# A change to a kernel

A Trainium2 kernel in raw Bass. Each change is traced through the code before it is run; then its result is given, and at the end why.

## The inputs

From the reference program:

~~~python
kernel_name = 'mk_adaln_d1_jaxref_r8_1d4467'
~~~

The reference program's inputs, by name, type and shape:

~~~text
L0_attn_x: float32 [4, 512, 128]
L0_attn_Wq: float32 [128, 128]
L0_attn_bq: float32 [128]
L0_attn_Wk: float32 [128, 128]
L0_attn_bk: float32 [128]
L0_attn_Wv: float32 [128, 128]
L0_attn_bv: float32 [128]
L0_attn_Wmix: float32 [128, 128]
L0_attn_bmix: float32 [128]
L0_ffn_in_proj_w: float32 [4, 384, 128]
L0_ffn_in_proj_b: float32 [4, 384]
L0_ffn_out_proj_w: float32 [4, 128, 128]
L0_ffn_out_proj_b: float32 [4, 128]
L0_ffn_ln1_w: float32 [4, 128]
L0_ffn_ln1_b: float32 [4, 128]
L0_ffn_lin1_w: float32 [4, 512, 128]
L0_ffn_lin1_b: float32 [4, 512]
L0_ffn_lin2_w: float32 [4, 128, 512]
L0_ffn_lin2_b: float32 [4, 128]
L0_ffn_ln2_w: float32 [4, 128]
L0_ffn_ln2_b: float32 [4, 128]
L0_ffn_gate_w: float32 [4, 128]
L0_ffn_gate_b: float32 [4]
L0_c: float32 [4, 128]
L0_wmod: float32 [128, 768]
~~~

## The kernel

This version passes the check below. Parts that the changes do not touch are left out, as marked.

~~~python
from contextlib import ExitStack
import concourse.bass as bass
from concourse import mybir
F32 = mybir.dt.float32
BF16 = mybir.dt.bfloat16
I32 = mybir.dt.int32
ALU = mybir.AluOpType
ACT = mybir.ActivationFunctionType
AX = mybir.AxisListType
P = 128
NB, S, D = 4, 512, 128
HD = 8
T = S // P
NE, TOPK, FF = 4, 2, 512
FC = FF // P
NQ = 4
NJ = 4
PARTS = 3
KROWS = PARTS * PARTS * HD
KALL = KROWS + PARTS
VW = 16
TICKS = NQ * T
PBUF = 4
RING = 3
EPS = 1e-5
SCALE = HD ** -0.5
MASKED = -1e30
NA = NB
NU = NA + NB * TOPK
W_IN, W_POST = 3 * D + 2, D + FF + FC * D + FC + 3
DMA = 16
def kind(u):
    return "A" if u < NA else "B"
ATTN_ITEMS = [
# ... lines 35 to 37 left out
PREP_ITEMS = {
    "A": [
        (0, 1, "loadA"), (0, 2, "ln1a"), (1, 0, "ln1b"), (1, 0, "nm1"), (1, 2, "hT-"), (1, 2, "hT"),
        (3, 0, "q-"), (3, 0, "q"), (3, 2, "q2"), (3, 2, "scrq"), (4, 0, "k-"), (4, 0, "k"), (4, 2, "k2"),
        (5, 0, "v-"), (5, 0, "v"), (6, 0, "scrk"),
    ],
    "B": [
        (0, 1, "loadB"), (2, 0, "q-"), (2, 0, "q"), (2, 2, "q2"), (2, 2, "scrq"), (2, 3, "k-"),
        (2, 3, "k"), (3, 1, "k2"), (3, 1, "scrk"), (4, 0, "v-"), (4, 0, "v"),
# ... lines 47 to 52 left out
POST_ITEMS = {
# ... lines 54 to 67 left out
TENSOR_ORDER = (("T0",), ("T1", "S0", "S1", "T2", "P"), ("S2",), ("T3", "S3"))
PIECES = {"out": 4}
PV_SLOT = 1
MISC = ("off0", "off1", "off2", "off3", "hT", "q", "k", "v", "O0", "O1", "aT", "opA", "opB", "h2T",
        "gate", "x1T", "ff0", "ff1", "ff2", "ff3", "out")
class Body:
    def __init__(self, first, count, misc_base):
        self.first, self.count, self.misc_base = first, count, misc_base
        u = first
        self.steps = kind(u) if 0 <= u < NU else None
# ... lines 78 to 87 left out
        self.misc = [n for _, _, n in self.items if n in MISC]
        users = [n for _, _, n in self.items if n.rstrip("-") in MISC]
        assert all(users[i + 1] == n[:-1] for i, n in enumerate(users) if n[-1] == "-"), users
    def at(self, u):
        self.u = u
        self.misc_now = self.misc_base + (u - self.first) * len(self.misc)
        return self
    def misc_use(self, name):
        return self.misc_now + self.misc.index(name)
def bodies():
    out, base = [], 0
    for first, count in ((-1, 1), (0, 1), (1, 1), (2, 1), (3, 1), (4, 1), (5, 1), (6, NU - 7), (NU - 1, 1), (NU, 1)):
        out.append(Body(first, count, base))
        base += count * len(out[-1].misc)
    return out
def walk(eng, slot_step, item, pv_step):
    def emit(b):
        for tick in range(TICKS):
            for slot in range(NJ):
                slot_step(b, tick, slot)
                if slot == PV_SLOT:
                    pv_step(b, tick)
                for t, c, name in b.items:
                    if (t, c) == (tick, slot):
                        item(b, name)
# ... lines 113 to 118 left out
def adaln_kernel(nc, x, w_attn, cols_attn, row_attn, w_exp, rows_exp, gate_wT, gate_b, cT, wmod, out):
    ctx = ExitStack()
    with ctx:
        def sb(name, shape, dt=F32):
            return ctx.enter_context(nc.sbuf_tensor(name, shape, dt))
        def pb(name, shape, dt=F32):
            return ctx.enter_context(nc.psum_tensor(name, shape, dt))
        def sem(name):
            return ctx.enter_context(nc.semaphore(name))
        kstk = sb("kstk", [P, NQ * NJ, S], BF16)
        qstk = sb("qstk", [P, NQ * NJ, S], BF16)
# ... lines 130 to 135 left out
        q_f = sb("q_f", [P, S])
        k_f = sb("k_f", [P, S])
        q_r = sb("q_r", [P, S])
        k_r = sb("k_r", [P, S])
        q_parts = sb("q_parts", [P, PARTS, S], BF16)
        k_parts = sb("k_parts", [P, PARTS, S], BF16)
        row_max = sb("row_max", [P, 2, T, NJ])
        max_r = sb("max_r", [P, 2, T, NJ])
        max_parts = sb("max_parts", [P, 2, T, PARTS, NJ], BF16)
        off_rows = sb("off_rows", [PARTS * NJ, 2, S], BF16)
# ... lines 146 to 189 left out
        before = sb("before", [P, NE, NE])
# ... lines 191 to 214 left out
        zeros = sb("zeros", [P, P])
        ones_row = sb("ones_row", [P, D])
        id_f = sb("id_f", [P, P])
        id_b = sb("id_b", [P, P], BF16)
        mask_q = sb("mask_q", [P, P], BF16)
        mask_k = sb("mask_k", [P, P], BF16)
        neg = sb("neg", [P, P], BF16)
        st_ps = pb("st_ps", [P, RING, S])
        s_ps = pb("s_ps", [P, RING, S])
        pv_ps = pb("pv_ps", [P, S])
        misc = pb("misc", [P, S])
        misc_b = misc[:, :].bitcast(BF16)
        misc_t = misc[:, :].rearrange("p (t d) -> p t d", t=T)
        stk_shape = [NQ * NJ, PARTS, PARTS, HD, S]
        q_dram = nc.dram_tensor("q_scratch", stk_shape, BF16).ap()
        k_dram = nc.dram_tensor("k_scratch", stk_shape, BF16).ap()
        mod_dram = nc.dram_tensor("mod_scratch", [NB, 6 * D], F32).ap()
        h2_dram = nc.dram_tensor("h2_scratch", [NB, S, D], F32).ap()
        h2T_dram = nc.dram_tensor("h2T_scratch", [NB, P, S], F32).ap()
        def hidden_bank(b, c):
            if b.steps:
                return misc[:, :]
            return st_ps[:, c, :] if c < RING else s_ps[:, c - RING, :]
        def tokens(a):
            return a.rearrange("(t p) d -> p t d", p=P)
        q_rows = q_dram.rearrange("(gp j sub) a i d n -> gp sub (a i d) j n", gp=2, j=NJ)
        k_rows = k_dram.rearrange("(gp j sub) a i d n -> gp sub (a i d) j n", gp=2, j=NJ)
# ... lines 242 to 245 left out
        setup_chain = sem("setup_chain")
        setup_pool = sem("setup_pool")
# ... lines 248 to 256 left out
        max_done = sem("max_done")
        parts_ready = sem("parts_ready")
        parts_chain = sem("parts_chain")
        off_in = [sem(f"off{g}_in") for g in range(NQ)]
# ... lines 261 to 263 left out
        misc_free = sem("misc_free")
# ... lines 265 to 272 left out
        rest_ready = {n: sem(f"{n}_rest_ready") for n in "qk"}
        part_ready = {n: sem(f"{n}_part_ready") for n in "qk"}
        split = {n: sem(f"{n}_split") for n in "qk"}
        scr_out = sem("scr_out")
        stk_in = [sem(f"stk{g}_in") for g in range(NQ)]
# ... lines 278 to 296 left out
        a_out = sem("a_out")
# ... lines 298 to 300 left out
        LOADS = {"pa": 1, "pb": 2, "qa": 2, "qb": 4, "a_out": 3, "const": 5, "scr": 2 * PARTS * PARTS}
        block = ctx.enter_context(nc.Block())
        def wait(eng, s, value, bare=False):
            if isinstance(value, int):
                if value > 0:
                    eng.wait_ge(s, value)
                return
            if bare or eng.engine == nc.sync.engine:
                value = eng.to_reg(value)
                true_since_setup, n = {nc.sync.engine: (mod_out, DMA), nc.gpsimd.engine: (consts_made, 1),
                                       nc.vector.engine: (silu_exp, 1)}[eng.engine]
                eng.wait_ge(true_since_setup, n)
            eng.wait_ge(s, value)
        def over_tiles(row):
            return row.unsqueeze(1).to_broadcast([P, T, D])
        class Chain:
            def __init__(self, eng, s, per, unit):
                self.eng, self.s, self.per, self.base, self.n = eng, s, per, unit * per, 0
            def link(self, ins, bare_next=False):
                self.n += 1
                ins.then_inc(self.s, 1)
                wait(self.eng, self.s, self.base + self.n, bare_next)
            def end(self):
                assert self.n == self.per, (self.n, self.per)
        @block.sync
        def _(sp):
# ... lines 327 to 334 left out
            def store_modulation():
                sp.wait_ge(mod_made, 1)
                sp.dma_start(mod_dram, mod4[:, :, :].rearrange("b m d -> b (m d)")).then_inc(mod_out, DMA)
            def slot_step(b, tick, slot):
                pass
            def pv_step(b, tick):
                pass
            def load_stack(v, g):
                wait(sp, st_full, (v - 1) * NJ * TICKS + NJ * T * (g + 1))
                wait(sp, s_full, (v - 1) * NJ * TICKS + NJ * T * (g + 1))
                for dst, src in ((qstk, q_rows), (kstk, k_rows)):
                    sp.dma_start(dst[0:KROWS, NJ * g:NJ * g + NJ, :], src[g // 2, g % 2]).then_inc(stk_in[g], DMA)
            def load_off(b, v, g, name):
                wait(sp, misc_free, b.misc_use(name) + 1)
                sp.dma_start(qstk[KROWS:KALL, NJ * g:NJ * g + NJ, :], off_rows[:, g % 2, :]).then_inc(off_in[g], DMA)
            def part_made(b, name, i):
                if i == 0:
                    wait(sp, misc_free, b.misc_use(name) + 1)
                else:
                    wait(sp, (part_ready if i == 1 else split)[name], b.u + 2)
            def item(b, name):
# ... lines 356 to 371 left out
                elif name == "loadB":
                    w = u + 1 - NA
                    wait(sp, sel_ready, w // TOPK + 1)
                    wait(sp, a_out, (w // TOPK + 1) * LOADS["a_out"] * DMA)
                    e = sp.value_load(nsel[0:1, bass.ds(w, 1)], min_val=0, max_val=NE - 1)
                    wait(sp, vpad_ready, (w + NA) * NQ - 1)
                    sp.dma_start(h_T[:, :], h2T_dram[w // TOPK]).then_inc(pb_in, DMA)
                    sp.dma_start(w_in[:, :], w_exp[e, :, 0:W_IN]).then_inc(pb_in, DMA)
                elif name == "scrq":
                    v = u + 1
                    for g in range(NQ):
                        wait(sp, stk_in[g], v * 2 * DMA)
                    for i in range(PARTS):
                        part_made(b, "q", i)
                        for a in range(PARTS):
                            sp.dma_start(q_dram[:, a, i], q_parts[:, i, :]).then_inc(scr_out, DMA)
                    if b.first < 0:
                        store_modulation()
                elif name == "scrk":
                    v = u + 1
                    for a in range(PARTS):
                        part_made(b, "k", a)
                        for i in range(PARTS):
                            sp.dma_start(k_dram[:, a, i], k_parts[:, a, :]).then_inc(scr_out, DMA)
                    wait(sp, scr_out, (v + 1) * LOADS["scr"] * DMA)
                elif name == "loadPA":
                    v = u - 1
# ... lines 399 to 420 left out
                elif name == "h2T":
# ... lines 422 to 426 left out
                    wait(sp, h2_ready, v + 1)
                    sp.dma_start(tokens(h2_dram[v]), h2[:, :, :]).then_inc(a_out, DMA)
                elif name == "nm4":
                    w = u - 1 - NA
# ... lines 431 to 435 left out
        def _(pool):
            chain = Chain(pool, setup_pool, 7, 0)
# ... lines 438 to 440 left out
            chain.link(nc.gpsimd.affine_select(out=id_f[:, :], in_=id_f[:, :], compare_op=ALU.not_equal, fill=1.0,
                                               base=0, pattern=[[-1, P]], channel_multiplier=1))
            chain.link(nc.gpsimd.tensor_copy(id_b[:, :], id_f[:, :]))
            chain.link(nc.gpsimd.affine_select(out=neg[:, :], in_=zeros[:, :], compare_op=ALU.is_ge, fill=MASKED,
                                               base=0, pattern=[[-1, P]], channel_multiplier=1))
            chain.link(nc.gpsimd.tensor_copy(mask_q[:, :], neg[:, :]))
            chain.link(nc.gpsimd.affine_select(out=mask_k[:, :], in_=zeros[:, :], compare_op=ALU.is_ge, fill=MASKED,
                                               base=0, pattern=[[1, P]], channel_multiplier=-1))
            chain.end()
            nc.gpsimd.memset(minus_half[:, :], -0.5).then_inc(consts_made, 1)
            pool.wait_ge(consts_made, 1)
            def slot_step(b, tick, slot):
                pass
            def pv_step(b, tick):
                pass
            pool_tt = nc.gpsimd.tensor_tensor
            def power(i, unit):
                pool.wait_ge(var_ready[i], unit + 1)
                nc.gpsimd.tensor_tensor(rstd0[:, i, :], var_e[:, i, :], minus_half[:, :], ALU.pow)\
                  .then_inc(pow_ready[i], 1)
            def place_v(v, g):
                gp, sub = g // 2, g % 2
                wait(pool, pv_done, (v - 1) * TICKS + T * (g + 1), bare=True)
                nc.gpsimd.tensor_copy(
                    vpad[:, :, g, :, sub * VW:sub * VW + HD],
                    v_sb[:, :, :].rearrange("p k (gp j sub d) -> p k gp j sub d", gp=2, j=NJ, sub=2)[:, :, gp, :, sub, :],
                ).then_inc(vpad_ready, 1)
            def item(b, name):
# ... lines 469 to 477 left out
                elif name in ("q", "k"):
                    full, rest, parts = (q_f, q_r, q_parts) if name == "q" else (k_f, k_r, k_parts)
                    wait(pool, misc_free, b.misc_use(name) + 1)
                    pool_tt(rest[:, :], full[:, :], parts[:, 0, :], ALU.subtract).then_inc(rest_ready[name], 1)
                elif name in ("q2", "k2"):
                    rest, parts = (q_r, q_parts) if name == "q2" else (k_r, k_parts)
                    wait(pool, part_ready[name[0]], u + 2)
                    pool_tt(parts[:, 2, :], rest[:, :], parts[:, 1, :], ALU.subtract).then_inc(split[name[0]], 1)
                elif name == "preA":
                    pool.wait_ge(qa_in, u * LOADS["qa"] * DMA)
                    c = Chain(pool, pre_chain, 1, u - 1)
                    c.link(pool_tt(row_t[:, :], row_a[:, :], mod_post[:, 0, :], ALU.mult))
                    pool_tt(x_pre[:, :, :], x_post[:, :, :], over_tiles(row_t[:, :]), ALU.add).then_inc(pre_ready["A"], 1)
                elif name == "nm2":
                    n = u - 1
                    wait(pool, a_out, n * LOADS["a_out"] * DMA)
                    c = Chain(pool, h2_chain, 2, n)
                    c.link(pool_tt(row_w[:, :], mod_post[:, 2, :], ones_row[:, :], ALU.add))
# ... lines 496 to 531 left out
        def _(act):
            act.wait_ge(cmod_in, 2 * DMA)
            nc.scalar.activation(c_e[:, :], c_T[:, :], ACT.Exp, scale=-1.0).then_inc(silu_exp, 1)
            def slot_step(b, tick, slot):
                if not b.steps:
                    return
                n = b.u * NJ * TICKS + NJ * tick + slot
                key = tick % T
                lo = key * P if b.steps == "A" else 0
                act.wait_ge(st_full, n + 1)
                if slot == 0:
                    wait(act, pv_done, b.u * TICKS + tick - (PBUF - 1))
                nc.scalar.activation(probs[:, tick % PBUF, slot, lo:S], st_ps[:, (NJ * tick + slot) % RING, lo:S],
                                     ACT.Exp, scale=SCALE).then_inc(exp_done, 1)
            def pv_step(b, tick):
                gp = {8: 0, 0: 1}.get(tick)
                if gp is None or (gp == 0 and not b.steps) or (gp == 1 and not b.post):
                    return
                unit = b.u if gp == 0 else b.u - 1
                act.wait_ge(pv_done, unit * TICKS + 8 * (gp + 1))
                nc.scalar.activation(att_u[:, gp, :], pv_ps[:, :], ACT.Copy).then_inc(ev_done, 1)
            def normalise(i, unit, dst, src):
                act.wait_ge(rstd_ready[i], unit + 1)
                for t in range(T):
                    ins = nc.scalar.activation(dst[:, t, :], src[:, t, :], ACT.Identity, bias=shift[:, i, t:t + 1],
                                               scale=rstd[:, i, t:t + 1])
                ins.then_inc(norm_ready[i], 1)
            def copy_off(b, v, g, name):
                act.wait_ge(misc_full, b.misc_use(name) + 1)
                wait(act, off_in[(g - 2) % NQ], (v + (g >= 2)) * DMA)
                nc.scalar.activation(off_rows[:, g % 2, :], misc_b[0:PARTS * NJ, 0:S], ACT.Copy).then_inc(misc_free, 1)
            def item(b, name):
# ... lines 564 to 579 left out
                elif name == "hT":
                    act.wait_ge(misc_full, b.misc_use(name) + 1)
                    ca, sa = mod_cols[:, 1, bass.ds(u + 1, 1)], mod_cols[:, 0, bass.ds(u + 1, 1)]
                    nc.scalar.activation(h_T[:, :], misc[:, :], ACT.Identity, bias=sa, scale=ca).then_inc(misc_free, 1)
                elif name in ("q", "k"):
                    act.wait_ge(misc_full, b.misc_use(name) + 1)
                    col = 0 if name == "q" else 1
                    bias = cols_a[:, col:col + 1] if b.prep == "A" else w_in[:, 3 * D + col:3 * D + col + 1]
                    full, parts = (q_f, q_parts) if name == "q" else (k_f, k_parts)
                    nc.scalar.activation(full[:, :], misc[:, :], ACT.Identity, bias=bias)
                    wait(act, scr_out, (u + 1) * LOADS["scr"] * DMA)
                    nc.scalar.activation(parts[:, 0, :], misc[:, :], ACT.Identity, bias=bias).then_inc(misc_free, 1)
                elif name in ("q2", "k2"):
                    rest, parts = (q_r, q_parts) if name == "q2" else (k_r, k_parts)
                    act.wait_ge(rest_ready[name[0]], u + 2)
                    nc.scalar.activation(parts[:, 1, :], rest[:, :], ACT.Copy).then_inc(part_ready[name[0]], 1)
                elif name == "v":
                    act.wait_ge(misc_full, b.misc_use(name) + 1)
                    wait(act, vpad_ready, (u + 1) * NQ)
                    nc.scalar.activation(v_sb[:, :, :], misc_t, ACT.Copy).then_inc(misc_free, 1)
                elif name == "aT":
                    act.wait_ge(misc_full, b.misc_use(name) + 1)
                    if b.post == "B":
                        act.wait_ge(wp_in, (u - NA) * DMA)
                    bias = cols_a[:, 2:3] if b.post == "A" else w_post[:, W_POST - 3:W_POST - 2]
                    nc.scalar.activation(attn_T[:, :], misc[:, :], ACT.Identity, bias=bias).then_inc(misc_free, 1)
# ... lines 606 to 626 left out
        def _(pe):
            pe.wait_ge(silu_made, 1)
            for m in range(6):
                ins = nc.tensor.matmul(misc[:, m * NB:(m + 1) * NB], w_mod[:, m * D:(m + 1) * D], c_s[:, :],
                                       start=True, stop=True)
            ins.then_inc(mod_mm, 1)
            for i in range(2):
                w = 3 * D
                nc.tensor.matmul(s_ps[0:NB, i, 0:w], c_s[:, :], w_mod[:, i * w:(i + 1) * w], start=True, stop=True)\
                  .then_inc(mod_mm, 1)
            pe.wait_ge(consts_made, 1)
            pe.wait_ge(consts_in, LOADS["const"] * DMA)
            pe.wait_ge(cols_made, 1)
            def score_tile(b, tick, c):
                knd, v = (b.steps, b.u) if tick < 8 else (b.prep, b.u + 1)
                if not knd:
                    return
                g = 2 + tick // T if tick < 8 else (tick - 8) // T
                t = tick % T
                n = b.u * NJ * TICKS + NJ * 8 + NJ * tick + c
                if t == 0 and c == 0:
                    if b.first < 0 and g == 0:
                        pe.wait_ge(mod_made, 1)
                        pe.wait_ge(ones_made, 1)
                    pe.wait_ge(stk_in[g], (v + 1) * 2 * DMA)
                i = NJ * tick + c
                wait(pe, max_done, n - (RING - 1 if i else 0))
                bank = s_ps[:, i % RING, :]
                h = NJ * g + c
                keys = (t + 1) * P if knd == "A" else S
                ins = nc.tensor.matmul(bank[:, 0:keys], qstk[0:KROWS, h, t * P:(t + 1) * P], kstk[0:KROWS, h, 0:keys],
                                       start=True, stop=(knd == "B"))
                if knd == "A":
                    ins = nc.tensor.matmul(bank[:, t * P:keys], id_b[:, :], mask_q[:, :], start=False, stop=True)
                ins.then_inc(s_full, 1)
            def key_scores(b, tick, j):
                if b.steps:
                    g, key = tick // T, tick % T
                    if key == 0 and j == 0:
                        pe.wait_ge(off_in[g], (b.u + 1) * DMA)
                    i = NJ * tick + j
                    wait(pe, exp_done, b.u * NJ * TICKS + i - (RING - 1 if i else 0))
                    lo = key * P if b.steps == "A" else 0
                    h = NJ * g + j
                    ins = nc.tensor.matmul(st_ps[:, i % RING, lo:S], kstk[0:KALL, h, key * P:(key + 1) * P],
                                           qstk[0:KALL, h, lo:S], start=True, stop=(b.steps == "B"))
                    if b.steps == "A":
                        ins = nc.tensor.matmul(st_ps[:, i % RING, lo:lo + P], id_b[:, :], mask_k[:, :], start=False, stop=True)
                    ins.then_inc(st_full, 1)
            def slot_step(b, tick, slot):
                for op in TENSOR_ORDER[slot]:
                    if op == "P":
                        attention_product(b, tick)
                    else:
                        {"T": key_scores, "S": score_tile}[op[0]](b, tick, int(op[1]))
            def pv_step(b, tick):
                pass
            def attention_product(b, tick):
# ... lines 685 to 694 left out
                for j in range(NJ):
                    ins = nc.tensor.matmul(pv_ps[32 * j:32 * j + 32, lo:S], vpad[:, key, g, j, :],
                                           probs[:, s % PBUF, j, lo:S], start=(key == 0 and g % 2 == 0),
                                           stop=(key == T - 1 and g % 2 == 1), tile_position=(0, 32 * j))
                ins.then_inc(pv_done, 1)
            def turn_off(b, v, g, name):
                pe.wait_ge(parts_ready, v * NQ + g + 1)
                wait(pe, misc_free, b.misc_use(name))
                for t in range(T):
                    ins = nc.tensor.transpose(misc_b[0:PARTS * NJ, t * P:(t + 1) * P],
                                              max_parts[:, g % 2, t, :, :].rearrange("p i j -> p (i j)"), id_b[:, :])
                ins.then_inc(misc_full, 1)
            def in_misc(b, name, columns, piece, bank=misc[:, :], free=None):
                what = name.rstrip("-")
                pieces, left = PIECES.get(what, 2), len(name) - len(what)
                if left == pieces - 1:
                    wait(pe, misc_free, b.misc_use(free) + 1 if free else b.misc_use(what))
                n = S // columns // pieces
                for t in range((pieces - 1 - left) * n, (pieces - left) * n):
                    ins = piece(t, bank[:, t * columns:(t + 1) * columns])
                if left == 0:
                    ins.then_inc(misc_full, 1)
            def turn(src):
                return lambda t, dst: nc.tensor.transpose(dst, src[:, t, :], id_f[:, :])
            def turn_att(i):
                def piece(t, dst):
                    tile, gp = 2 * i + t // 2, t % 2
                    return nc.tensor.transpose(dst, att_u[:, gp, tile * P:(tile + 1) * P], id_f[:, :])
                return piece
            def to_features(w, src):
                def piece(t, dst):
                    return nc.tensor.matmul(dst, w, src[:, t * S // 2:(t + 1) * S // 2], start=True, stop=True)
                return piece
            def to_tokens(src, w):
                return lambda t, dst: nc.tensor.matmul(dst, src[:, t * P:(t + 1) * P], w, start=True, stop=True)
            def second_product(t, dst):
                for c in range(FC):
                    i = D + FF + c * D
                    ins = nc.tensor.matmul(dst, hid[:, c, t * P:(t + 1) * P], w_post[:, i:i + D],
                                           start=(c == 0), stop=(c == FC - 1))
                return ins
            def item(b, name):
                u = b.u
                w_qkv = w_a if b.prep == "A" else w_in
                what, first = name.rstrip("-"), name[-1] == "-"
                if what == "off0":
                    turn_off(b, u + 1, 0, name)
                elif what in ("off1", "off2", "off3"):
                    turn_off(b, u, int(name[3]), name)
                elif what == "hT":
                    if first:
                        pe.wait_ge(norm_ready[0], u + 2)
                    in_misc(b, name, P, turn(x_n))
                elif what in ("q", "k"):
                    if b.prep == "B" and name == "q-":
                        pe.wait_ge(pb_in, (u + 2 - NA) * LOADS["pb"] * DMA)
                    i = 0 if what == "q" else D
                    in_misc(b, name, S // 2, to_features(w_qkv[:, i:i + D], h_T))
                elif what == "v":
                    in_misc(b, name, P, to_tokens(h_T, w_qkv[:, 2 * D:3 * D]))
                elif what in ("O0", "O1"):
                    if first:
                        pe.wait_ge(ev_done, 2 * u)
                    in_misc(b, name, P, turn_att(int(what[1])))
                elif what == "aT":
                    in_misc(b, name, P, turn(attn))
                elif what == "opA":
                    in_misc(b, name, P, to_tokens(attn_T, w_a[:, 3 * D:4 * D]))
                elif what == "opB":
                    if first:
                        pe.wait_ge(wp_in, (u - NA) * DMA)
                    in_misc(b, name, P, to_tokens(attn_T, w_post[:, 0:D]))
                elif what == "h2T":
                    if first:
                        pe.wait_ge(norm_ready[1], u)
                    in_misc(b, name, P, turn(h2_n))
                elif what == "gate":
                    pe.wait_ge(hsum_ready, u)
                    wait(pe, misc_free, b.misc_use(name))
                    nc.tensor.matmul(misc[:, 0:NE], h_sum_b[:, :], gw[:, :], start=True, stop=True).then_inc(misc_full, 1)
                elif what == "x1T":
                    if first:
                        pe.wait_ge(norm_ready[2], u - NA)
                    in_misc(b, name, P, turn(x1_n))
                elif what in ("ff0", "ff1", "ff2", "ff3"):
                    i = D + int(what[2]) * P
                    in_misc(b, name, S // 2, to_features(w_post[:, i:i + P], x1_T), hidden_bank(b, int(what[2])),
                            None if b.steps else "x1T")
                elif what == "out":
                    in_misc(b, name, P, second_product)
            walk(pe, slot_step, item, pv_step)
        @block.vector
        def _(dve):
            v = nc.vector
            chain = Chain(dve, setup_chain, 22, 0)
            dve.wait_ge(silu_exp, 1)
            chain.link(v.tensor_scalar(c_e[:, :], c_e[:, :], 1.0, None, ALU.add))
            chain.link(v.reciprocal(c_s[:, :], c_e[:, :]))
            v.tensor_tensor(c_s[:, :], c_s[:, :], c_T[:, :], ALU.mult).then_inc(silu_made, 1)
            dve.wait_ge(mod_mm, 1)
            chain.link(v.tensor_copy(mod_cols[:, :, :].rearrange("p m b -> p (m b)"), misc[:, 0:6 * NB]))
            v.tensor_scalar(mod_cols[:, 1:5:3, :], mod_cols[:, 1:5:3, :], 1.0, None, ALU.add).then_inc(cols_made, 1)
            def setup_rest():
                dve.wait_ge(mod_mm, 3)
# ... lines 799 to 806 left out
                chain.link(v.tensor_scalar(mod_s[:, :, :], mod_s[:, :, :], -1.0, None, ALU.add))
                v.tensor_tensor(g_mod, mod_s[:, :, :], mod_a[:, :, :], ALU.mult).then_inc(mod_made, 1)
                chain.link(v.memset(kstk[64:96, :, :], 1.0))
                chain.link(v.memset(vpad[:, :, :, :, :], 0.0))
# ... lines 811 to 820 left out
            def ln_stats(chain, i, src):
                for t in range(T):
                    ins = v.bn_stats(stats[:, i, t, :], src[:, t, :])
                chain.link(ins, bare_next=True)
                for t in range(T):
                    ins = v.bn_aggr(mv[:, i, t, :], stats[:, i, t, :])
                chain.link(ins)
                v.tensor_scalar(var_e[:, i, :], mv[:, i, :, 1], EPS, None, ALU.add).then_inc(var_ready[i], 1)
            def ln_end(chain, i, unit):
                dve.wait_ge(pow_ready[i], unit + 1)
                a, c = newton[:, i, 0, :], newton[:, i, 1, :]
                chain.link(v.tensor_tensor(a, rstd0[:, i, :], rstd0[:, i, :], ALU.mult))
                chain.link(v.tensor_tensor(c, a, var_e[:, i, :], ALU.mult))
                chain.link(v.tensor_scalar(a, c, -0.5, 1.5, ALU.mult, ALU.add))
                chain.link(v.tensor_tensor(rstd[:, i, :], a, rstd0[:, i, :], ALU.mult))
                chain.end()
                v.scalar_tensor_tensor(out=shift[:, i, :], in0=mv[:, i, :, 0], scalar=-1.0, in1=rstd[:, i, :],
                                       op0=ALU.mult, op1=ALU.mult).then_inc(rstd_ready[i], 1)
            def slot_step(b, tick, c):
                knd, unit = (b.steps, b.u) if tick < 8 else (b.prep, b.u + 1)
                if not knd:
                    return
                g = 2 + tick // T if tick < 8 else (tick - 8) // T
                t = tick % T
                keys = (t + 1) * P if knd == "A" else S
                n = b.u * NJ * TICKS + NJ * 8 + NJ * tick + c
                dve.wait_ge(s_full, n + 1)
                v.tensor_reduce(row_max[:, g % 2, t, c:c + 1], s_ps[:, (NJ * tick + c) % RING, 0:keys], AX.X, ALU.max)\
                 .then_inc(max_done, 1)
            def split_max(unit, g, n):
                q = g % 2
                dve.wait_ge(max_done, n)
                chain = Chain(dve, parts_chain, 3, unit * NQ + g)
                chain.link(v.tensor_scalar(max_parts[:, q, :, 0, :], row_max[:, q, :, :], -1.0, None, ALU.mult))
                chain.link(v.scalar_tensor_tensor(out=max_r[:, q, :, :], in0=row_max[:, q, :, :], scalar=-1.0,
                                                  in1=max_parts[:, q, :, 0, :], op0=ALU.mult, op1=ALU.subtract))
                chain.link(v.tensor_copy(max_parts[:, q, :, 1, :], max_r[:, q, :, :]))
                chain.end()
                v.tensor_tensor(max_parts[:, q, :, 2, :], max_r[:, q, :, :], max_parts[:, q, :, 1, :], ALU.subtract)\
                 .then_inc(parts_ready, 1)
            def pv_step(b, tick):
                pass
# ... lines 863 to 953 left out
def kernel(**inputs):
# ... lines 955 to 983 left out
    args = [nc.dram_tensor(k, v.shape, _mybir.dt.from_np(v.dtype), kind="ExternalInput").ap() for k, v in arrays.items()]
    args.append(nc.dram_tensor("out_x", arrays["in_x"].shape, _mybir.dt.float32, kind="ExternalOutput").ap())
# ... lines 986 to 989 left out
~~~

## The check

Each version is built for the chip and then run in the instruction-level simulator with its race detector on. The run must end, and the outputs must be finite and agree with the reference within bounds. A version can fail by a data race, a semaphore race, a deadlock, NaN or inf, wrong values, a read of memory that it has not written, or a refusal by the build. The simulator fills memory that was never written with NaN and refuses most reads of bytes that still belong to an earlier tile.

## Change 1, to the kernel above

~~~diff
--- before.py
+++ after.py
@@ -2,6 +2,7 @@
 import concourse.bass as bass
 from concourse import mybir
 F32 = mybir.dt.float32
+F32R = mybir.dt.float32r
 BF16 = mybir.dt.bfloat16
 I32 = mybir.dt.int32
 ALU = mybir.AluOpType
@@ -15,9 +16,12 @@
 FC = FF // P
 NQ = 4
 NJ = 4
-PARTS = 3
-KROWS = PARTS * PARTS * HD
+PARTS = 2
+HALF = 64
+PROD = PARTS * PARTS * HD
+KROWS = PROD + 1
 KALL = KROWS + PARTS
+SLOTS = NQ * NJ // 2
 VW = 16
 TICKS = NQ * T
 PBUF = 4
@@ -38,12 +42,12 @@
 PREP_ITEMS = {
     "A": [
         (0, 1, "loadA"), (0, 2, "ln1a"), (1, 0, "ln1b"), (1, 0, "nm1"), (1, 2, "hT-"), (1, 2, "hT"),
-        (3, 0, "q-"), (3, 0, "q"), (3, 2, "q2"), (3, 2, "scrq"), (4, 0, "k-"), (4, 0, "k"), (4, 2, "k2"),
+        (3, 0, "q-"), (3, 0, "q"), (3, 2, "scrq"), (4, 0, "k-"), (4, 0, "k"),
         (5, 0, "v-"), (5, 0, "v"), (6, 0, "scrk"),
     ],
     "B": [
-        (0, 1, "loadB"), (2, 0, "q-"), (2, 0, "q"), (2, 2, "q2"), (2, 2, "scrq"), (2, 3, "k-"),
-        (2, 3, "k"), (3, 1, "k2"), (3, 1, "scrk"), (4, 0, "v-"), (4, 0, "v"),
+        (0, 1, "loadB"), (2, 0, "q-"), (2, 0, "q"), (2, 2, "scrq"), (2, 3, "k-"),
+        (2, 3, "k"), (3, 1, "scrk"), (4, 0, "v-"), (4, 0, "v"),
     ],
     "all": [
         (6, 0, "stk0"), (8, 2, "vp0"), (9, 2, "stk1"), (10, 1, "vp1"), (12, 2, "mx0"), (12, 2, "stk2"),
@@ -65,7 +69,8 @@
         (12, 1, "ln4"), (12, 3, "nm4"),
     ],
 }
-TENSOR_ORDER = (("T0",), ("T1", "S0", "S1", "T2", "P"), ("S2",), ("T3", "S3"))
+TENSOR_ORDER = (("T0", "S1"), ("T1", "S0", "P"), ("T2", "S3"), ("T3", "S2"))
+PAIRED = (1, 0, 3, 2)
 PIECES = {"out": 4}
 PV_SLOT = 1
 MISC = ("off0", "off1", "off2", "off3", "hT", "q", "k", "v", "O0", "O1", "aT", "opA", "opB", "h2T",
@@ -125,8 +130,8 @@
             return ctx.enter_context(nc.psum_tensor(name, shape, dt))
         def sem(name):
             return ctx.enter_context(nc.semaphore(name))
-        kstk = sb("kstk", [P, NQ * NJ, S], BF16)
-        qstk = sb("qstk", [P, NQ * NJ, S], BF16)
+        kstk = sb("kstk", [P, SLOTS, S], F32R)
+        qstk = sb("qstk", [P, SLOTS, S], F32R)
         probs = sb("probs", [P, PBUF, NJ, S])
         vpad = sb("vpad", [P, T, NQ, NJ, 2 * VW])
         v_sb = sb("v_sb", [P, T, D])
@@ -135,14 +140,13 @@
         h_T = sb("h_T", [P, S])
         q_f = sb("q_f", [P, S])
         k_f = sb("k_f", [P, S])
-        q_r = sb("q_r", [P, S])
-        k_r = sb("k_r", [P, S])
-        q_parts = sb("q_parts", [P, PARTS, S], BF16)
-        k_parts = sb("k_parts", [P, PARTS, S], BF16)
-        row_max = sb("row_max", [P, 2, T, NJ])
-        max_r = sb("max_r", [P, 2, T, NJ])
-        max_parts = sb("max_parts", [P, 2, T, PARTS, NJ], BF16)
-        off_rows = sb("off_rows", [PARTS * NJ, 2, S], BF16)
+        q_hi = sb("q_hi", [P, S], F32R)
+        k_hi = sb("k_hi", [P, S], F32R)
+        q_lo = sb("q_lo", [P, S])
+        k_lo = sb("k_lo", [P, S])
+        row_max = sb("row_max", [P, 2, T, 2, NJ // 2])
+        max_parts = sb("max_parts", [P, 2, T, 2, PARTS, NJ // 2])
+        off_rows = sb("off_rows", [PARTS * NJ, 2, S])
         w_a = sb("w_a", [P, 4 * D])
         cols_a = sb("cols_a", [P, 3])
         row_a = sb("row_a", [P, D])
@@ -216,18 +220,17 @@
         ones_row = sb("ones_row", [P, D])
         id_f = sb("id_f", [P, P])
         id_b = sb("id_b", [P, P], BF16)
-        mask_q = sb("mask_q", [P, P], BF16)
-        mask_k = sb("mask_k", [P, P], BF16)
-        neg = sb("neg", [P, P], BF16)
+        id_2 = sb("id_2", [P, 2, P], BF16)
+        mask_q = sb("mask_q", [P, 2, P], BF16)
+        mask_k = sb("mask_k", [P, 2, P], BF16)
         st_ps = pb("st_ps", [P, RING, S])
         s_ps = pb("s_ps", [P, RING, S])
         pv_ps = pb("pv_ps", [P, S])
         misc = pb("misc", [P, S])
-        misc_b = misc[:, :].bitcast(BF16)
         misc_t = misc[:, :].rearrange("p (t d) -> p t d", t=T)
         stk_shape = [NQ * NJ, PARTS, PARTS, HD, S]
-        q_dram = nc.dram_tensor("q_scratch", stk_shape, BF16).ap()
-        k_dram = nc.dram_tensor("k_scratch", stk_shape, BF16).ap()
+        q_dram = nc.dram_tensor("q_scratch", stk_shape, F32).ap()
+        k_dram = nc.dram_tensor("k_scratch", stk_shape, F32).ap()
         mod_dram = nc.dram_tensor("mod_scratch", [NB, 6 * D], F32).ap()
         h2_dram = nc.dram_tensor("h2_scratch", [NB, S, D], F32).ap()
         h2T_dram = nc.dram_tensor("h2T_scratch", [NB, P, S], F32).ap()
@@ -237,8 +240,9 @@
             return st_ps[:, c, :] if c < RING else s_ps[:, c - RING, :]
         def tokens(a):
             return a.rearrange("(t p) d -> p t d", p=P)
-        q_rows = q_dram.rearrange("(gp j sub) a i d n -> gp sub (a i d) j n", gp=2, j=NJ)
-        k_rows = k_dram.rearrange("(gp j sub) a i d n -> gp sub (a i d) j n", gp=2, j=NJ)
+        heads = "(gp jj half sub) a i d n -> gp sub half (a i d) jj n"
+        q_rows = q_dram.rearrange(heads, gp=2, jj=2, half=2, sub=2)
+        k_rows = k_dram.rearrange(heads, gp=2, jj=2, half=2, sub=2)
         consts_in = sem("consts_in")
         cmod_in = sem("cmod_in")
         consts_made = sem("consts_made")
@@ -270,8 +274,6 @@
         pow_ready = [sem(f"pow{i}_ready") for i in range(4)]
         rstd_ready = [sem(f"rstd{i}_ready") for i in range(4)]
         norm_ready = [sem(f"norm{i}_ready") for i in range(4)]
-        rest_ready = {n: sem(f"{n}_rest_ready") for n in "qk"}
-        part_ready = {n: sem(f"{n}_part_ready") for n in "qk"}
         split = {n: sem(f"{n}_split") for n in "qk"}
         scr_out = sem("scr_out")
         stk_in = [sem(f"stk{g}_in") for g in range(NQ)]
@@ -298,7 +300,7 @@
         x1_ready = sem("x1_ready")
         acc_ready = sem("acc_ready")
         b_out = sem("b_out")
-        LOADS = {"pa": 1, "pb": 2, "qa": 2, "qb": 4, "a_out": 3, "const": 5, "scr": 2 * PARTS * PARTS}
+        LOADS = {"pa": 1, "pb": 2, "qa": 2, "qb": 4, "a_out": 3, "const": 5, "scr": 2 * PARTS * PARTS, "stk": 4, "off": 2}
         block = ctx.enter_context(nc.Block())
         def wait(eng, s, value, bare=False):
             if isinstance(value, int):
@@ -343,15 +345,16 @@
                 wait(sp, st_full, (v - 1) * NJ * TICKS + NJ * T * (g + 1))
                 wait(sp, s_full, (v - 1) * NJ * TICKS + NJ * T * (g + 1))
                 for dst, src in ((qstk, q_rows), (kstk, k_rows)):
-                    sp.dma_start(dst[0:KROWS, NJ * g:NJ * g + NJ, :], src[g // 2, g % 2]).then_inc(stk_in[g], DMA)
+                    for half in range(2):
+                        row = HALF * half
+                        sp.dma_start(dst[row:row + PROD, 2 * g:2 * g + 2, :].bitcast(F32), src[g // 2, g % 2, half])\
+                          .then_inc(stk_in[g], DMA)
             def load_off(b, v, g, name):
                 wait(sp, misc_free, b.misc_use(name) + 1)
-                sp.dma_start(qstk[KROWS:KALL, NJ * g:NJ * g + NJ, :], off_rows[:, g % 2, :]).then_inc(off_in[g], DMA)
-            def part_made(b, name, i):
-                if i == 0:
-                    wait(sp, misc_free, b.misc_use(name) + 1)
-                else:
-                    wait(sp, (part_ready if i == 1 else split)[name], b.u + 2)
+                for half in range(2):
+                    row = HALF * half
+                    sp.dma_start(qstk[row + KROWS:row + KALL, 2 * g:2 * g + 2, :].bitcast(F32),
+                                 off_rows[4 * half:4 * half + 4, g % 2, :]).then_inc(off_in[g], DMA)
             def item(b, name):
                 u = b.u
                 if name == "stk3":
@@ -380,19 +383,23 @@
                 elif name == "scrq":
                     v = u + 1
                     for g in range(NQ):
-                        wait(sp, stk_in[g], v * 2 * DMA)
+                        wait(sp, stk_in[g], v * LOADS["stk"] * DMA)
+                    wait(sp, misc_free, b.misc_use("q") + 1)
                     for i in range(PARTS):
-                        part_made(b, "q", i)
-                        for a in range(PARTS):
-                            sp.dma_start(q_dram[:, a, i], q_parts[:, i, :]).then_inc(scr_out, DMA)
+                        sp.dma_start(q_dram[:, 0, i], q_hi[:, :].bitcast(F32)).then_inc(scr_out, DMA)
+                    wait(sp, split["q"], v + 1)
+                    for i in range(PARTS):
+                        sp.dma_start(q_dram[:, 1, i], q_lo[:, :]).then_inc(scr_out, DMA)
                     if b.first < 0:
                         store_modulation()
                 elif name == "scrk":
                     v = u + 1
+                    wait(sp, misc_free, b.misc_use("k") + 1)
                     for a in range(PARTS):
-                        part_made(b, "k", a)
-                        for i in range(PARTS):
-                            sp.dma_start(k_dram[:, a, i], k_parts[:, a, :]).then_inc(scr_out, DMA)
+                        sp.dma_start(k_dram[:, a, 0], k_hi[:, :].bitcast(F32)).then_inc(scr_out, DMA)
+                    wait(sp, split["k"], v + 1)
+                    for a in range(PARTS):
+                        sp.dma_start(k_dram[:, a, 1], k_lo[:, :]).then_inc(scr_out, DMA)
                     wait(sp, scr_out, (v + 1) * LOADS["scr"] * DMA)
                 elif name == "loadPA":
                     v = u - 1
@@ -434,19 +441,28 @@
             sp.wait_ge(b_out, NB * TOPK * DMA)
         @block.gpsimd
         def _(pool):
-            chain = Chain(pool, setup_pool, 7, 0)
+            chain = Chain(pool, setup_pool, 14, 0)
             nc.gpsimd.memset(ones_row[:, :], 1.0)
             chain.link(nc.gpsimd.memset(id_f[:, :], 0.0))
             chain.link(nc.gpsimd.memset(zeros[:, :], 0.0))
-            chain.link(nc.gpsimd.affine_select(out=id_f[:, :], in_=id_f[:, :], compare_op=ALU.not_equal, fill=1.0,
-                                               base=0, pattern=[[-1, P]], channel_multiplier=1))
-            chain.link(nc.gpsimd.tensor_copy(id_b[:, :], id_f[:, :]))
-            chain.link(nc.gpsimd.affine_select(out=neg[:, :], in_=zeros[:, :], compare_op=ALU.is_ge, fill=MASKED,
-                                               base=0, pattern=[[-1, P]], channel_multiplier=1))
-            chain.link(nc.gpsimd.tensor_copy(mask_q[:, :], neg[:, :]))
-            chain.link(nc.gpsimd.affine_select(out=mask_k[:, :], in_=zeros[:, :], compare_op=ALU.is_ge, fill=MASKED,
-                                               base=0, pattern=[[1, P]], channel_multiplier=-1))
+            nc.gpsimd.affine_select(out=id_f[:, :], in_=id_f[:, :], compare_op=ALU.not_equal, fill=1.0,
+                                    base=0, pattern=[[-1, P]], channel_multiplier=1)
+            for c in range(2):
+                for rows, first in ((P, HALF * c - HALF), (HALF, HALF * c)):
+                    chain.link(nc.gpsimd.affine_select(
+                        out=id_2[0:rows, c, :], in_=zeros[0:rows, :], compare_op=ALU.not_equal, fill=1.0,
+                        base=first, pattern=[[-1, P]], channel_multiplier=1))
+                    chain.link(nc.gpsimd.affine_select(
+                        out=mask_q[0:rows, c, :], in_=zeros[0:rows, :], compare_op=ALU.is_ge, fill=MASKED,
+                        base=first, pattern=[[-1, P]], channel_multiplier=1))
+                    chain.link(nc.gpsimd.affine_select(
+                        out=mask_k[0:rows, c, :], in_=zeros[0:rows, :], compare_op=ALU.is_ge, fill=MASKED,
+                        base=-first, pattern=[[1, P]], channel_multiplier=-1))
             chain.end()
+            for half in range(2):
+                row = HALF * half + PROD
+                nc.gpsimd.memset(qstk[row:row + 1, :, :], 0.0)
+                nc.gpsimd.memset(kstk[row:row + 1 + PARTS, :, :], 1.0)
             nc.gpsimd.memset(minus_half[:, :], -0.5).then_inc(consts_made, 1)
             pool.wait_ge(consts_made, 1)
             def slot_step(b, tick, slot):
@@ -476,13 +492,9 @@
                 elif name == "st4":
                     power(3, u - 1 - NA)
                 elif name in ("q", "k"):
-                    full, rest, parts = (q_f, q_r, q_parts) if name == "q" else (k_f, k_r, k_parts)
+                    full, hi, lo = (q_f, q_hi, q_lo) if name == "q" else (k_f, k_hi, k_lo)
                     wait(pool, misc_free, b.misc_use(name) + 1)
-                    pool_tt(rest[:, :], full[:, :], parts[:, 0, :], ALU.subtract).then_inc(rest_ready[name], 1)
-                elif name in ("q2", "k2"):
-                    rest, parts = (q_r, q_parts) if name == "q2" else (k_r, k_parts)
-                    wait(pool, part_ready[name[0]], u + 2)
-                    pool_tt(parts[:, 2, :], rest[:, :], parts[:, 1, :], ALU.subtract).then_inc(split[name[0]], 1)
+                    pool_tt(lo[:, :], full[:, :], hi[:, :].bitcast(F32), ALU.subtract).then_inc(split[name], 1)
                 elif name == "preA":
                     pool.wait_ge(qa_in, u * LOADS["qa"] * DMA)
                     c = Chain(pool, pre_chain, 1, u - 1)
@@ -558,8 +570,8 @@
                 ins.then_inc(norm_ready[i], 1)
             def copy_off(b, v, g, name):
                 act.wait_ge(misc_full, b.misc_use(name) + 1)
-                wait(act, off_in[(g - 2) % NQ], (v + (g >= 2)) * DMA)
-                nc.scalar.activation(off_rows[:, g % 2, :], misc_b[0:PARTS * NJ, 0:S], ACT.Copy).then_inc(misc_free, 1)
+                wait(act, off_in[(g - 2) % NQ], (v + (g >= 2)) * LOADS["off"] * DMA)
+                nc.scalar.activation(off_rows[:, g % 2, :], misc[0:PARTS * NJ, :], ACT.Copy).then_inc(misc_free, 1)
             def item(b, name):
                 u = b.u
                 if name == "off0":
@@ -585,14 +597,10 @@
                     act.wait_ge(misc_full, b.misc_use(name) + 1)
                     col = 0 if name == "q" else 1
                     bias = cols_a[:, col:col + 1] if b.prep == "A" else w_in[:, 3 * D + col:3 * D + col + 1]
-                    full, parts = (q_f, q_parts) if name == "q" else (k_f, k_parts)
+                    full, hi = (q_f, q_hi) if name == "q" else (k_f, k_hi)
+                    wait(act, scr_out, (u + 1) * LOADS["scr"] * DMA)
                     nc.scalar.activation(full[:, :], misc[:, :], ACT.Identity, bias=bias)
-                    wait(act, scr_out, (u + 1) * LOADS["scr"] * DMA)
-                    nc.scalar.activation(parts[:, 0, :], misc[:, :], ACT.Identity, bias=bias).then_inc(misc_free, 1)
-                elif name in ("q2", "k2"):
-                    rest, parts = (q_r, q_parts) if name == "q2" else (k_r, k_parts)
-                    act.wait_ge(rest_ready[name[0]], u + 2)
-                    nc.scalar.activation(parts[:, 1, :], rest[:, :], ACT.Copy).then_inc(part_ready[name[0]], 1)
+                    nc.scalar.activation(hi[:, :], misc[:, :], ACT.Identity, bias=bias).then_inc(misc_free, 1)
                 elif name == "v":
                     act.wait_ge(misc_full, b.misc_use(name) + 1)
                     wait(act, vpad_ready, (u + 1) * NQ)
@@ -637,6 +645,11 @@
             pe.wait_ge(consts_made, 1)
             pe.wait_ge(consts_in, LOADS["const"] * DMA)
             pe.wait_ge(cols_made, 1)
+            def masked(bank, half, mask):
+                for c in range(2):
+                    rows = slice(HALF * half, HALF * half + HALF)
+                    ins = nc.tensor.matmul(bank, id_2[rows, c, :], mask[rows, c, :], start=False, stop=(c == 1))
+                return ins
             def score_tile(b, tick, c):
                 knd, v = (b.steps, b.u) if tick < 8 else (b.prep, b.u + 1)
                 if not knd:
@@ -648,30 +661,32 @@
                     if b.first < 0 and g == 0:
                         pe.wait_ge(mod_made, 1)
                         pe.wait_ge(ones_made, 1)
-                    pe.wait_ge(stk_in[g], (v + 1) * 2 * DMA)
+                    pe.wait_ge(stk_in[g], (v + 1) * LOADS["stk"] * DMA)
                 i = NJ * tick + c
                 wait(pe, max_done, n - (RING - 1 if i else 0))
                 bank = s_ps[:, i % RING, :]
-                h = NJ * g + c
+                half, h = PAIRED[c] % 2, 2 * g + PAIRED[c] // 2
+                rows = slice(HALF * half, HALF * half + KROWS)
                 keys = (t + 1) * P if knd == "A" else S
-                ins = nc.tensor.matmul(bank[:, 0:keys], qstk[0:KROWS, h, t * P:(t + 1) * P], kstk[0:KROWS, h, 0:keys],
+                ins = nc.tensor.matmul(bank[:, 0:keys], qstk[rows, h, t * P:(t + 1) * P], kstk[rows, h, 0:keys],
                                        start=True, stop=(knd == "B"))
                 if knd == "A":
-                    ins = nc.tensor.matmul(bank[:, t * P:keys], id_b[:, :], mask_q[:, :], start=False, stop=True)
+                    ins = masked(bank[:, t * P:keys], half, mask_q)
                 ins.then_inc(s_full, 1)
             def key_scores(b, tick, j):
                 if b.steps:
                     g, key = tick // T, tick % T
                     if key == 0 and j == 0:
-                        pe.wait_ge(off_in[g], (b.u + 1) * DMA)
+                        pe.wait_ge(off_in[g], (b.u + 1) * LOADS["off"] * DMA)
                     i = NJ * tick + j
                     wait(pe, exp_done, b.u * NJ * TICKS + i - (RING - 1 if i else 0))
                     lo = key * P if b.steps == "A" else 0
-                    h = NJ * g + j
-                    ins = nc.tensor.matmul(st_ps[:, i % RING, lo:S], kstk[0:KALL, h, key * P:(key + 1) * P],
-                                           qstk[0:KALL, h, lo:S], start=True, stop=(b.steps == "B"))
+                    half, h = j % 2, 2 * g + j // 2
+                    rows = slice(HALF * half, HALF * half + KALL)
+                    ins = nc.tensor.matmul(st_ps[:, i % RING, lo:S], kstk[rows, h, key * P:(key + 1) * P],
+                                           qstk[rows, h, lo:S], start=True, stop=(b.steps == "B"))
                     if b.steps == "A":
-                        ins = nc.tensor.matmul(st_ps[:, i % RING, lo:lo + P], id_b[:, :], mask_k[:, :], start=False, stop=True)
+                        ins = masked(st_ps[:, i % RING, lo:lo + P], half, mask_k)
                     ins.then_inc(st_full, 1)
             def slot_step(b, tick, slot):
                 for op in TENSOR_ORDER[slot]:
@@ -701,8 +716,8 @@
                 pe.wait_ge(parts_ready, v * NQ + g + 1)
                 wait(pe, misc_free, b.misc_use(name))
                 for t in range(T):
-                    ins = nc.tensor.transpose(misc_b[0:PARTS * NJ, t * P:(t + 1) * P],
-                                              max_parts[:, g % 2, t, :, :].rearrange("p i j -> p (i j)"), id_b[:, :])
+                    ins = nc.tensor.transpose(misc[0:PARTS * NJ, t * P:(t + 1) * P],
+                                              max_parts[:, g % 2, t].rearrange("p h i j -> p (h i j)"), id_f[:, :])
                 ins.then_inc(misc_full, 1)
             def in_misc(b, name, columns, piece, bank=misc[:, :], free=None):
                 what = name.rstrip("-")
@@ -786,7 +801,7 @@
         @block.vector
         def _(dve):
             v = nc.vector
-            chain = Chain(dve, setup_chain, 22, 0)
+            chain = Chain(dve, setup_chain, 21, 0)
             dve.wait_ge(silu_exp, 1)
             chain.link(v.tensor_scalar(c_e[:, :], c_e[:, :], 1.0, None, ALU.add))
             chain.link(v.reciprocal(c_s[:, :], c_e[:, :]))
@@ -806,7 +821,6 @@
                 chain.link(v.tensor_scalar(mod_s[:, :, :], g_mod, 0.0, 2.0, ALU.is_ge, ALU.mult))
                 chain.link(v.tensor_scalar(mod_s[:, :, :], mod_s[:, :, :], -1.0, None, ALU.add))
                 v.tensor_tensor(g_mod, mod_s[:, :, :], mod_a[:, :, :], ALU.mult).then_inc(mod_made, 1)
-                chain.link(v.memset(kstk[64:96, :, :], 1.0))
                 chain.link(v.memset(vpad[:, :, :, :, :], 0.0))
                 for g in range(NQ):
                     i = (g % 2) * VW + HD
@@ -845,18 +859,16 @@
                 keys = (t + 1) * P if knd == "A" else S
                 n = b.u * NJ * TICKS + NJ * 8 + NJ * tick + c
                 dve.wait_ge(s_full, n + 1)
-                v.tensor_reduce(row_max[:, g % 2, t, c:c + 1], s_ps[:, (NJ * tick + c) % RING, 0:keys], AX.X, ALU.max)\
-                 .then_inc(max_done, 1)
+                half, j = PAIRED[c] % 2, PAIRED[c] // 2
+                v.tensor_reduce(row_max[:, g % 2, t, half, j:j + 1], s_ps[:, (NJ * tick + c) % RING, 0:keys], AX.X, ALU.max,
+                                negate=True).then_inc(max_done, 1)
             def split_max(unit, g, n):
                 q = g % 2
                 dve.wait_ge(max_done, n)
-                chain = Chain(dve, parts_chain, 3, unit * NQ + g)
-                chain.link(v.tensor_scalar(max_parts[:, q, :, 0, :], row_max[:, q, :, :], -1.0, None, ALU.mult))
-                chain.link(v.scalar_tensor_tensor(out=max_r[:, q, :, :], in0=row_max[:, q, :, :], scalar=-1.0,
-                                                  in1=max_parts[:, q, :, 0, :], op0=ALU.mult, op1=ALU.subtract))
-                chain.link(v.tensor_copy(max_parts[:, q, :, 1, :], max_r[:, q, :, :]))
+                chain = Chain(dve, parts_chain, 1, unit * NQ + g)
+                chain.link(v.tensor_copy(max_parts[:, q, :, :, 0, :].bitcast(F32R), row_max[:, q]))
                 chain.end()
-                v.tensor_tensor(max_parts[:, q, :, 2, :], max_r[:, q, :, :], max_parts[:, q, :, 1, :], ALU.subtract)\
+                v.tensor_tensor(max_parts[:, q, :, :, 1, :], row_max[:, q], max_parts[:, q, :, :, 0, :], ALU.subtract)\
                  .then_inc(parts_ready, 1)
             def pv_step(b, tick):
                 pass
~~~

### Trace

Step 1. The hunks in diff order.
- `F32R` is added. `PARTS` goes 3 to 2; `HALF` = 64, `PROD` = 32, `KROWS` = 33, `KALL` = 35, `SLOTS` = 8.
- `PREP_ITEMS` loses `q2` and `k2`.
- `TENSOR_ORDER` becomes T0 S1 | T1 S0 P | T2 S3 | T3 S2, and `PAIRED` = (1, 0, 3, 2) is new.
- `kstk` and `qstk` become [128, 8, 512] F32R. `q_hi`, `q_lo`, `k_hi`, `k_lo` replace the parts. `row_max`, `max_parts` and `off_rows` change shape.
- `id_2`, `mask_q` and `mask_k` become two-piece; `neg` and `misc_b` go. The DRAM scratch becomes F32.
- The sync engine's loads split per half. `scr` = 8, `stk` = 4, `off` = 2.
- Pool setup is rebuilt with 14 links. It also sets rows of `qstk` and `kstk`.
- Pool and scalar items for q and k change; `copy_off` changes.
- On PE, `masked` is new, and `score_tile`, `key_scores` and `turn_off` change.
- On DVE, the chain is 21, the reduce uses `PAIRED` and `negate`, and `split_max` is shorter.

Step 2. Pool chain count. Two linked memsets plus 2 × 2 × 3 selects give 14, equal to `Chain(pool, setup_pool, 14, 0)`. The DVE chain loses one printed link (`kstk[64:96]`), 22 to 21. Both counts agree.

Step 3. Are the identity and mask pieces right? For c = 1, rows 64..127 come from the first select, with base 0: the fill lands at column p = (p − 64) + 64. Rows 0..63 come from the second, with base 64: column p + 64. Both halves therefore send local row r to output 64c + r. `mask_q` keeps zero where 64c + r ≥ column, and `mask_k` is its mirror. Each rewrite of rows 0..63 follows a linked select. This closes.

Step 4. Who writes the stack rows before PE reads them? Rows 0..31 and 64..95 come from `load_stack`. Row 32 (and 96) of `qstk` is 0.0 and of `kstk` is 1.0, so it adds zero. `kstk` rows 33, 34 are 1.0 through `kstk[row:row + 1 + PARTS]`, and `qstk` rows 33, 34 come from `load_off`. PE waits on `consts_made`, the increment of the Pool memset behind these. `KROWS` = 33 reaches all of them, and `KALL` = 35 matches.

Step 5. DMA counts. `load_stack` issues 2 tensors × 2 halves = 4, matching `LOADS["stk"]`. `load_off` issues 2, matching `off`. `scrq` issues 4 and `scrk` issues 4, matching `scr` = 8. A source of 4 off rows is (i, j) for one half, and the destination is 2 partitions × 2 slots × 512: the same order and 2048 elements each. In `turn_off` the flattened (h i j) puts half 1 at rows 4..7, as `off_rows[4 * half:4 * half + 4]` reads. These close.

Step 6. Reuse of q and k buffers. ACT waits `scr_out` at (u + 1) × 8 × 16 before it writes `full` and `hi`. The earlier stores of `q_lo` and `k_lo` waited on `split`, so Pool's reads of `full` and `hi` are over by then. Pool then waits on `misc_free` before reading and `scrq` waits on `split["q"]` before storing `q_lo`. The removed `q2` and `k2` waits protected removed buffers; the order that the `rest_ready` wait also gave `full`, the `scr_out` wait now gives.

Step 7. Do the half tiles collide on one bank? The Trainium skill's PSUM page says that two TensorE writes from different row tiles into one bank may not run together. The score product and both `masked` products of one tile use the same half, 64h onward. Between tiles of another half in one ring bank, such as S0 and then S3, stands the `max_done` or `exp_done` wait; for the S tiles its cover rests on the count of step 8. Nothing else is found here.

Step 8. Does the new order of S tiles fit the counting semaphore `s_full`? PE runs `{"T": key_scores, "S": score_tile}[op[0]](b, tick, int(op[1]))`, so S1 calls `score_tile` with c = 1 before S0 calls it with c = 0. `score_tile` selects `i = NJ * tick + c` and `bank = s_ps[:, i % RING, :]`. `PAIRED[c]` changes only the head, not the bank. Each call ends with `ins.then_inc(s_full, 1)`.

DVE uses c = slot, in the order 0, 1, 2, 3, with `dve.wait_ge(s_full, n + 1)` and a read of bank `(NJ * tick + c) % RING`.

Step 9. First trip: unit −1, tick 8. The offset is −64 + 32 + 32 = 0.
- PE S1: n = 1, i = 33, bank 0. The wait value is −1, so none is made. `s_full` becomes 1.
- PE S0: n = 0, i = 32, bank 2. `s_full` becomes 2.
- DVE c = 0: n = 0, waits for 1, reads bank 32 % 3 = 2.
The count of 1 is supplied by S1, which wrote bank 0. S0's write of bank 2 is unordered with DVE's read of bank 2. T1 is empty in this body (`b.steps` is None), so S0 follows closely and may be in flight during the read.

Step 10. Middle and last trips. Unit 3, tick 4: offset 192 + 32 + 16 = 240. S1 is n = 241, i = 17, bank 2, and raises `s_full` to 241. DVE c = 0 waits for 241 and reads bank 16 % 3 = 1, which S0 has yet to write. For c = 1 the wait is for two increments, and both S1 and S0 are done. For c = 2 the wait is for three, met by S3, while S2's bank is read. So half of all tiles are read without order, to the last tick of the last unit that has scores.

Step 11. Could another wait close this? The DVE `slot_step` has only the `s_full` wait. `max_done` points the other way: it holds PE back for a read, not DVE for a write. The chain waits in `split_max` count DVE work. No printed line orders S0 before the c = 0 reduction.

Step 12. Does the order also lock up? S1 with n = 4k + 1 needs `max_done` 4k − 1, met by reads that need `s_full` up to 4k − 1, and 4k tiles were issued. S3 with n = 4k + 3 needs 4k + 1, met by the read that S1's increment releases. No cycle arises.

Step 13. Remaining places. `split_max` links the copy before the subtract that reads it. The transpose is fp32 to fp32 with `id_f`. `id_b` loses its writer, and no printed reader remains. `attention_product`, the bodies' `__init__`, and `setup_rest` are partly left out and are not judged.

Step 14. Ranking. The missing order between PE's write of S0's bank and DVE's reduction is present on every schedule, from the first tick. The same access can show as a read of the never-written bank 2, or as wrong row maxima. The race detector is expected to report first: a PE write and a DVE read of one PSUM bank with nothing between them. The forecast is a data race.

Verdict before the run: it fails with a data race (chance of passing: 4 in 100).

### Result

The version was refused by the build.

~~~text
AssertionError: memset: ap has dtype dt.float32r, which MEMSET cannot write (the compiler back end fails NEFF generation with NCC_IXCG864, an ISA check); memset a float32 bitcast of the access pattern instead, ap.bitcast(dt.float32), which fills it with the constant's float32 bits (a float32r matmul truncates the low 12 mantissa bits of whatever the tile holds)
  line 998, in kernel: adaln_kernel(nc, *args)
  line 442, in adaln_kernel: @block.gpsimd
  line 464, in _: nc.gpsimd.memset(qstk[row:row + 1, :, :], 0.0)
~~~

## Trying a fix

The message refuses `nc.gpsimd.memset(qstk[row:row + 1, :, :], 0.0)`: MEMSET cannot write float32r. The change made `qstk` and `kstk` F32R and added both memsets; the `kstk` one is the same slip, not yet reached. Each needs the float32 bitcast that `load_stack` already uses. The tiles stay F32R for the products.

Behind the refusal stands the fault of steps 8 to 11. S1 raises `s_full` to 1, and the reduction of c = 0 takes that count for bank 2. S1 also runs ahead of the waits under `t == 0 and c == 0`: `stk_in`, and on the first trip `mod_made` and `ones_made`. `TENSOR_ORDER` has to issue S0, S1, S2, S3; `PAIRED[c]` already swaps the heads, so each T product still stands beside a score of the other half.

~~~diff
--- before.py
+++ after.py
@@ -70,5 +70,5 @@
     ],
 }
-TENSOR_ORDER = (("T0", "S1"), ("T1", "S0", "P"), ("T2", "S3"), ("T3", "S2"))
+TENSOR_ORDER = (("T0", "S0"), ("T1", "S1", "P"), ("T2", "S2"), ("T3", "S3"))
 PAIRED = (1, 0, 3, 2)
 PIECES = {"out": 4}
@@ -462,6 +462,6 @@
             for half in range(2):
                 row = HALF * half + PROD
-                nc.gpsimd.memset(qstk[row:row + 1, :, :], 0.0)
-                nc.gpsimd.memset(kstk[row:row + 1 + PARTS, :, :], 1.0)
+                nc.gpsimd.memset(qstk[row:row + 1, :, :].bitcast(F32), 0.0)
+                nc.gpsimd.memset(kstk[row:row + 1 + PARTS, :, :].bitcast(F32), 1.0)
             nc.gpsimd.memset(minus_half[:, :], -0.5).then_inc(consts_made, 1)
             pool.wait_ge(consts_made, 1)
~~~

Both memsets now write float32, and 0.0 and 1.0 lose nothing when the product truncates them. Counts and sizes stay as they were. With S0 first, increment n + 1 of `s_full` belongs to tile n, and the stack waits precede every score of their group. S0 waits only for reductions of earlier ticks, so no cycle is seen. A further build rule for float32r operands, or a left-out reader of `id_b`, could still show. A pass is more likely than not. Chance of passing: 70 in 100.

The patched version failed with a data race.

~~~text
RaceCondition: Serialization hazard (Pool instruction with Q7 core 0 writing SBUF partitions 32-47 then Pool instruction with Q7 core 2 writing SBUF partitions 32-47): the earlier instruction is Pool instruction #23 and engine Pool is only synchronized with Pool instructions through #21 when the current instruction issues; two Q7 cores both reading, or both writing, the same 16 SBUF partitions at the same time can corrupt data and hang the Pool engine (seen on trn2 hardware). Make the Pool engine wait for the earlier instruction's completion before it issues the current one.
Earlier instruction:
I-918 :  PL Memset out=[dt.float32@kstk_set+131072:[[4096, 3], [1, 4096]]] mode=Const constant=1065353216 
Current instruction:
I-921 :  PL Memset out=[dt.float32@minus_half_set:[[4, 128], [1, 4]]] mode=Const constant=3204448256  update:S[consts_made]++1
~~~

### A second try, on top of the first

The first fault is gone: the build accepts the bitcasts, and the run reaches a second one that the refusal hid. The change's setup memsets start at partition 32 or 96, and Pool's cores are counted from that start. The first `kstk` memset, rows 32 to 34, therefore runs on core 0; the `minus_half` memset, starting at partition 0, writes partitions 32 to 47 with core 2. Pool is synchronized only through #21, the memset is #23, and no link stands between them. The first `qstk` memset has the same fault, and both at row 96 meet core 6 of `minus_half`. All four must finish before `minus_half` issues. Linking each in the setup chain supplies that: 14 + 2 × 2 = 18 links, with `chain.end()` after the loop.

~~~diff
--- before.py
+++ after.py
@@ -442,5 +442,5 @@
         @block.gpsimd
         def _(pool):
-            chain = Chain(pool, setup_pool, 14, 0)
+            chain = Chain(pool, setup_pool, 18, 0)
             nc.gpsimd.memset(ones_row[:, :], 1.0)
             chain.link(nc.gpsimd.memset(id_f[:, :], 0.0))
@@ -459,9 +459,9 @@
                         out=mask_k[0:rows, c, :], in_=zeros[0:rows, :], compare_op=ALU.is_ge, fill=MASKED,
                         base=-first, pattern=[[1, P]], channel_multiplier=-1))
-            chain.end()
             for half in range(2):
                 row = HALF * half + PROD
-                nc.gpsimd.memset(qstk[row:row + 1, :, :].bitcast(F32), 0.0)
-                nc.gpsimd.memset(kstk[row:row + 1 + PARTS, :, :].bitcast(F32), 1.0)
+                chain.link(nc.gpsimd.memset(qstk[row:row + 1, :, :].bitcast(F32), 0.0))
+                chain.link(nc.gpsimd.memset(kstk[row:row + 1 + PARTS, :, :].bitcast(F32), 1.0))
+            chain.end()
             nc.gpsimd.memset(minus_half[:, :], -0.5).then_inc(consts_made, 1)
             pool.wait_ge(consts_made, 1)
~~~

Each of the four memsets is now waited for before the next Pool instruction issues, so `minus_half` finds partitions 32 to 47 and 96 to 111 idle. The count of 18 agrees with `chain.end()`. The wait on `consts_made` behind `minus_half` covers the later Pool work, whose printed operands start at partition 0. The run stopped in setup, so the main loop under the new score order has yet to be seen; that is the remaining risk. Chance of passing: 72 in 100.

The patched version passed the check.

The run confirms that both setup faults are gone; the patched version was not run on a chip. The score order was not tested alone. "still" in the first cause is false: before, T0 stood beside S1 of half 0, T2 beside S3 likewise. "S0 waits only" omits `stk_in`, `mod_made` and `ones_made`. The change's aim is kept. One link behind the last of the four memsets might suffice; that was untested.

## Why change 1 failed

The rule that MEMSET cannot write float32r comes from the build's message. Before the change `kstk` was `BF16`, and its constant rows were set on the vector engine with `v.memset(kstk[64:96, :, :], 1.0)`. That dtype and that engine kept both faults away.

The second rule concerns Pool. The Trainium skill's GPSIMD page says that consecutive Pool instructions are not a barrier between the Q7 cores. Because the cores are counted from the operand's start partition, two instructions with different starts can have two cores read, or two cores write, the same 16 partitions, and a wait or an explicit drain is then needed between them. The bitcasts alone do not supply one.

On a chip. The build refuses this version, so no program exists and nothing reaches a chip.

The trace in hindsight. Step 4 went wrong. It cited `kstk[row:row + 1 + PARTS, :, :]` and asked only who writes the rows, assuming that the memset could write that dtype. The printed `kstk = sb("kstk", [P, SLOTS, S], F32R)` gave the dtype, and the same diff adds `.bitcast(F32)` in `load_stack`, `load_off` and the Pool subtract but not in the memsets. Also, `KROWS` = 33 stops at row 32; only `KALL` = 35 reaches rows 33 and 34.

Steps 2 and 4 also passed over the unlinked memsets. The count of 14 agreed, and `consts_made` served the PE readers, but neither orders these memsets before `minus_half`, which starts at another partition.

Steps 8, 10 and 11 recount correctly, and so do the numbers of step 9. Its "S0 follows closely" need not hold: on that trip S0 first waits for `mod_made`, `ones_made` and `stk_in[0]`, and S1 waits for none of them. The ordering fault follows from the code, but no run showed it: the refusal and then the race in setup came first, and the patched version already has the order S0, S1, S2, S3. Step 14 ranked it first, although a build refusal precedes any simulated race.

To carry over. When a change retypes a tensor to float32r, check the dtype of every instruction that writes it, memsets included, before looking at ordering. Bitcasts added at some uses but not at others mark the places to check. When a Pool instruction starts at a new partition, check for a wait or an explicit drain between it and any other Pool instruction in which another core also reads, or also writes, the same 16 partitions.
